# A change to a kernel

A Trainium2 kernel in raw Bass. Each change is traced through the code before it is run; then its result is given, and at the end why.

## The inputs

From the reference program:

~~~python
kernel_name = 'mk_adj_resnorm_d2_adj_r2_d5391d'
_drawn_inputs = setup_inputs
def setup_inputs(seed: int=0):
    np.random.seed(seed)
    _w = jnp.asarray
    def _rec_inputs():
        import jax
        import jax.numpy as jnp
        _gk = jax.random.key(seed)
        x = 7.22e-05 + 1 * jax.random.normal(jax.random.fold_in(_gk, 1), (16, 512, 256), jnp.float32)
        _w = (1.0 + jnp.arange(512, dtype=jnp.float32)) ** (-0.5)
        _w = _w / _w.mean()
        _pij = jnp.clip(0.03125 * _w[:, None] * _w[None, :], 0.0, 1.0)
        _a = jax.random.uniform(jax.random.fold_in(_gk, 2), (16, 512, 512)) < _pij
        adj = _a.astype(jnp.int32)
        return (x, adj)
    x, adj = _rec_inputs()
    def _L0_gnn_setup():
        import jax, jax.numpy as jnp
        import numpy as np
        ALPHA = 0.2
        NEG_INF = -1000000000.0
        key = jax.random.key(seed)
        k1, k2, k3, k4 = jax.random.split(key, 4)
        B, N, IN, OUT = (8, 1024, 256, 32)
        graph_input = jax.random.normal(k1, (B, N, IN), dtype=jnp.float32)
        adj = jax.random.randint(k2, (B, N, N), 0, 2, dtype=jnp.int32)
        W_fc = jax.random.normal(k3, (OUT, IN), dtype=jnp.float32) * (1.0 / np.sqrt(IN))
        W_attn = jax.random.normal(k4, (1, 2 * OUT), dtype=jnp.float32) * (1.0 / np.sqrt(2 * OUT))
        return {'graph_input': graph_input, 'adj': adj, 'W_fc': W_fc, 'W_attn': W_attn}
    _L0_gnn_all = _L0_gnn_setup()
    _L0_gnn_in = {k: v for k, v in _L0_gnn_all.items() if k in ('W_fc', 'W_attn')}
    del _L0_gnn_all
    def _L1_gnn_setup():
        import jax, jax.numpy as jnp
        import numpy as np
        B, N, H, NH = (8, 512, 256, 8)
        DK = H // NH
        key = jax.random.key(seed)
        ks = jax.random.split(key, 6)
        x = jax.random.normal(ks[0], (B, N, H), dtype=jnp.float32)
        adj = jax.random.randint(ks[1], (B, N, N), 0, 2, dtype=jnp.int32)
        adj = jnp.maximum(adj, jnp.eye(N, dtype=jnp.int32)[None])
        s = 1.0 / np.sqrt(H)
        Wq = jax.random.normal(ks[2], (H, H), dtype=jnp.float32) * s
        Wk = jax.random.normal(ks[3], (H, H), dtype=jnp.float32) * s
        Wv = jax.random.normal(ks[4], (H, H), dtype=jnp.float32) * s
        Wg = jax.random.normal(ks[5], (H, 2 * H), dtype=jnp.float32) * (1.0 / np.sqrt(2 * H))
        bg = jnp.zeros((H,), dtype=jnp.float32)
        return {'x': x, 'adj': adj, 'Wq': Wq, 'Wk': Wk, 'Wv': Wv, 'Wg': Wg, 'bg': bg}
    _L1_gnn_all = _L1_gnn_setup()
    _L1_gnn_in = {k: v for k, v in _L1_gnn_all.items() if k in ('Wq', 'Wk', 'Wv', 'Wg', 'bg')}
    del _L1_gnn_all
    return {'x': x, 'adj': adj, 'L0_gnn_W_fc': _L0_gnn_in['W_fc'], 'L0_gnn_W_attn': _L0_gnn_in['W_attn'], 'L1_gnn_Wq': _L1_gnn_in['Wq'], 'L1_gnn_Wk': _L1_gnn_in['Wk'], 'L1_gnn_Wv': _L1_gnn_in['Wv'], 'L1_gnn_Wg': _L1_gnn_in['Wg'], 'L1_gnn_bg': _L1_gnn_in['bg']}
def setup_inputs(seed=0):
    import zlib
    import numpy as np
    out = dict(_drawn_inputs(seed))
    spreads = {'L1_gnn_bg': (0.0, 0.49)}
    factors = {}
    for name, (base, spread) in spreads.items():
        noise = np.random.default_rng([zlib.crc32(name.encode()), seed]).standard_normal(out[name].shape)
        drawn = base * np.exp(spread * noise) if base else spread * noise
        out[name] = jnp.asarray(drawn.astype(out[name].dtype))
    for name, factor in factors.items():
        out[name] = (out[name] * factor).astype(out[name].dtype)
    return out
~~~

## The kernel

This version passes the check below. Parts that the changes do not touch are left out, as marked.

~~~python
from contextlib import ExitStack
import concourse.bass as bass
from concourse import mybir
ALU = mybir.AluOpType
ACT = mybir.ActivationFunctionType
F32 = mybir.dt.float32
F32R = mybir.dt.float32r
BF16 = mybir.dt.bfloat16
I32 = mybir.dt.int32
P = 128
NH = 8
MASKED = -1e30
# ... lines 13 to 15 left out
def two_layer_gat(nc, x, adj, w_fc, w_attn, wq_t, wk_t, wv_t, wg_t, bg, eye, out):
    B, N, H = x.shape
    NT = N // P
    KT = H // P
    DK = H // NH
    HPH = P // DK
    OF = w_fc.shape[0]
    SCALE = float(DK) ** -0.5
# ... lines 24 to 30 stand in the diff
        return qq, j, r, qq // 2 * HPH + j, qq % 2 * 2 + r
    def by_vector(u):
        return u % 4 == 3
    def vector_copies(u):
        return (u + 1) // 4
    def scalar_copies(u):
        return u + 1 - vector_copies(u)
    def wait(eng, sem, value):
        if not (isinstance(value, int) and value <= 0):
            eng.wait_ge(sem, value)
    def hold(eng):
        eng.nop(nofuse=True)
    with ExitStack() as ctx:
        def sb(name, shape, dt=F32):
            return ctx.enter_context(nc.sbuf_tensor(name, shape, dt))
        def sem(name):
            return ctx.enter_context(nc.semaphore(name))
        x_in = sb("x_in", [P, 2, NT, H])
        adj_in = sb("adj_in", [P, NT, N], I32)
        mask_add = sb("mask_add", [P, 2, NT, N], BF16)
        z = sb("z", [P, NT, N])
        z_t = sb("z_t", [P, NT, N])
        hx = sb("hx", [P, NT, H])
        ey = sb("ey", [P, NT, H])
# ... lines 55 to 63 stand in the diff
        recip_b = sb("recip_b", [P, N])
        c_t = sb("c_t", [P, 2, N])
        th = sb("th", [P, KT, N])
        diff = sb("diff", [P, KT, N])
        summ = sb("summ", [P, KT, N])
        y_out = sb("y_out", [P, NT, H])
        w_hi = sb("w_hi", [P, 4, KT, H], F32R)
        w_lo = sb("w_lo", [P, 4, KT, H], F32R)
        w_gc = sb("w_gc", [P, KT, H])
# ... lines 73 to 77 left out
        half_b = sb("half_b", [P, KT])
# ... lines 79 to 90 left out
        stats = sb("stats", [P, 2, NT, 6])
        mean_var = sb("mean_var", [P, 2, NT, 2])
        var_eps = sb("var_eps", [P, 2, NT])
        rstd = sb("rstd", [P, 2, NT])
        neg_mean = sb("neg_mean", [P, NT])
        neg_half = sb("neg_half", [P, NT])
        ps_s = [ctx.enter_context(nc.psum_tensor(f"ps_s{k}", [P, N], F32)) for k in range(2)]
        ps_t = [ctx.enter_context(nc.psum_tensor(f"ps_t{k}", [P, N], F32)) for k in range(2)]
        ps_c = ctx.enter_context(nc.psum_tensor("ps_c", [P, N], F32))
        misc = [ctx.enter_context(nc.psum_tensor(f"misc{k}", [P, N], F32)) for k in range(3)]
# ... lines 101 to 109 left out
        packed = [sem(f"packed{h}") for h in range(NH)]
        stored = sem("stored")
        f_done = sem("f_done")
        mask_done = sem("mask_done")
        f2_rows = sem("f2_rows")
        z_masked = sem("z_masked")
# ... lines 116 to 121 left out
        z_copied = sem("z_copied")
        z_rec_done = sem("z_rec_done")
        agg_done = sem("agg_done")
        h_done = sem("h_done")
        e_done = sem("e_done")
        res_done = sem("res_done")
        y1_done = sem("y1_done")
# ... lines 129 to 131 left out
        x1_done = sem("x1_done")
        x1_turned = sem("x1_turned")
        x1_copied = sem("x1_copied")
        x1_hi_done = sem("x1_hi_done")
        x1_lo_done = sem("x1_lo_done")
        qk_mm = sem("qk_mm")
        qk_hi = sem("qk_hi")
        qk_lo = sem("qk_lo")
        v_mm = sem("v_mm")
        v_done = sem("v_done")
        s_mm = sem("s_mm")
        s_masked = sem("s_masked")
# ... lines 144 to 147 left out
        c_mm = sem("c_mm")
# ... lines 149 to 152 left out
        rec_copied = sem("rec_copied")
        c_done = sem("c_done")
        gate_mm = sem("gate_mm")
        tanh_done = sem("tanh_done")
        ds_done = sem("ds_done")
        u_done = sem("u_done")
        y2_done = sem("y2_done")
        y_turned = sem("y_turned")
        stats2 = sem("stats2")
        aggr2 = sem("aggr2")
        rstd2 = sem("rstd2")
# ... lines 164 to 178 stand in the diff
            sp.dma_start(fc_in, w_fc).then_inc(consts_in, 16)
            sp.dma_start(attn_in[:], w_attn).then_inc(consts_in, 16)
            sp.dma_start(gate_b[:], bg).then_inc(consts_in, 16)
            def load_x(g, par):
                src = x[bass.ds(g, 1)].rearrange("g (t p) i -> p (g t) i", p=P)
                sp.dma_start(x_in[:, par], src).then_inc(x_loaded, 16)
            def load_adj(g):
                src = adj[bass.ds(g, 1)].rearrange("g (t p) m -> p (g t) m", p=P)
                sp.dma_start(adj_in[:], src).then_inc(adj_loaded, 16)
            load_x(0, 0)
            load_adj(0)
            raw = probs_t[:].rearrange("p a h k q -> p (a h k) q")
            for n, w in enumerate((wq_t, wk_t, wv_t)):
                sp.dma_start(raw[:, KT * n:KT * n + KT], w.rearrange("(t p) o -> p t o", p=P)).then_inc(weights_in, 16)
            sp.dma_start(raw[:, 3 * KT:4 * KT], wg_t[H:2 * H].rearrange("(t p) o -> p t o", p=P)).then_inc(weights_in, 16)
            sp.dma_start(w_gc[:], wg_t[0:H].rearrange("(t p) o -> p t o", p=P)).then_inc(weights_in, 16)
# ... lines 195 to 210 stand in the diff
                            sp.wait_ge(qk_lo, 4 * b + 4)
# ... lines 212 to 221 stand in the diff
                            sp.wait_ge(qk_lo, 4 * (b + 1) + 2)
# ... lines 223 to 233 stand in the diff
        def _(pe):
            mm = nc.tensor.matmul
            pe.wait_ge(consts_in, 64)
            for a in range(2):
                last = mm(misc[0][:, a * H:a * H + H], attn_in[:, a:a + 1].to_broadcast([OF, P]), fc_in,
                          start=True, stop=True)
            last.then_inc(wf_mm, 1)
            def scores(b, u):
                qq, j, r, h, qt = unit(u)
# ... lines 243 to 249 stand in the diff
                    if by_vector(u - 2):
                        wait(pe, p_vector, U // 4 * b + vector_copies(u - 2))
                    else:
                        wait(pe, p_scalar, 3 * U // 4 * b + scalar_copies(u - 2))
                else:
                    if by_vector(u - 2 + U):
                        wait(pe, p_vector, U // 4 * (b - 1) + vector_copies(u - 2 + U))
# ... lines 257 to 259 left out
                for kt in range(NT):
                    last = nc.tensor.transpose(ps_t[u % 2][:, kt * P:kt * P + P],
                                               probs[:, u % 2, kt * P:kt * P + P], ident[:])
                last.then_inc(p_turned, 1)
            def attend_v(b, qq, kt):
                half, qh = qq // 2, qq % 2
                if kt == 0:
                    u = qq * Q + Q - 1
                    pe.wait_ge(p_vector, U // 4 * b + vector_copies(u))
                    pe.wait_ge(p_scalar, 3 * U // 4 * b + scalar_copies(u))
                    if qq == 0:
                        pe.wait_ge(v_done, 2 * b + 2)
                    if qh == 0:
                        wait(pe, c_done, 2 * b + half)
                for j in range(HPH):
                    h = half * HPH + j
                    last = mm(ps_c[j * DK:j * DK + DK, qh * 2 * P:qh * 2 * P + 2 * P], v[:, kt, h * DK:h * DK + DK],
                              probs_t[:, qq % 2, j, kt], start=(kt == 0), stop=(kt == NT - 1))
                if kt == NT - 1:
                    last.then_inc(c_mm, 1)
            def recip_rows(b, half, bank):
                pe.wait_ge(rec_wide, 2 * b + half + 1)
                for qt in range(NT):
# ... lines 283 to 293 stand in the diff
                for u in range(U):
                    if attend:
                        scores(b, u)
                    if u >= 2 and attend:
# ... lines 298 to 314 stand in the diff
                        for t in range(NT):
# ... lines 316 to 331 stand in the diff
                        bank = misc[2 - t % 2]
# ... lines 333 to 428 stand in the diff
            run(pe, step)
        @block.vector
        def _(dve):
            vec = nc.vector
            raw = probs_t[:].rearrange("p a h k q -> p (a h k) q")
            vec.memset(neg_half[:], -0.5).then_inc(half_done, 1)
# ... lines 435 to 446 left out
            def node_terms(g, par, t):
                if t == 0:
                    dve.wait_ge(x_loaded, 16 * g + 16)
                for a in range(2):
                    wait(dve, f_done, 2 * NT * g + 2 * t + a - 1)
                    vec.tensor_tensor_reduce(y_out[:, (2 * t + a) % 2], x_in[:, par, t], wf[:, a], 1.0, 0.0,
                                             ALU.mult, ALU.add, f12[:, par, a, t:t + 1]).then_inc(f_done, 1)
            def copy_turned(b, u):
                qq, j, r, h, qt = unit(u)
                dve.wait_ge(p_turned, U * b + u + 1)
                wait(dve, c_mm, 4 * b + qq - 1)
                vec.tensor_copy(probs_t[:, qq % 2, j, :, r * P:r * P + P],
                                ps_t[u % 2][:].rearrange("p (k q) -> p k q", k=NT)).then_inc(p_vector, 1)
            def recip(b, half, par):
                hs = slice(half * HPH, half * HPH + HPH)
                dve.wait_ge(s_exp, U * b + U // 2 * (half + 1))
                vec.tensor_tensor(s_val[:, hs], s_sum[:, hs],
                                  valid[:, par].unsqueeze(1).to_broadcast([P, HPH, NT]), ALU.mult).then_inc(sum_valid, 1)
                dve.wait_ge(sum_valid, 2 * b + half + 1)
                vec.reciprocal(s_rec[:, hs], s_val[:, hs]).then_inc(rec_done, 1)
                dve.wait_ge(rec_done, 2 * b + half + 1)
                wait(dve, rec_rows, 2 * b + half)
                vec.tensor_copy(s_wide[:], s_rec[:, hs].rearrange("p j t -> p t j").unsqueeze(3)
                                .to_broadcast([P, NT, HPH, DK])).then_inc(rec_wide, 1)
            def normalise(b, half):
                dve.wait_ge(c_mm, 4 * b + 2 * half + 2)
                dve.wait_ge(rec_copied, 2 * b + half + 1)
# ... lines 474 to 480 stand in the diff
                if isinstance(b, int) and b == -1:
# ... lines 482 to 501 stand in the diff
                            wait(dve, z_turned, NT * p)
                            dve.wait_ge(f2_rows, p + 1)
                        dve.wait_ge(mask_done, p + 1)
                        hold(dve)
                        vec.tensor_tensor_reduce(z[:, t], misc[0][:], mask_add[:, nxt, t], 1.0, -BIG,
                                                 ALU.add, ALU.max, z_max[:, t:t + 1]).then_inc(z_masked, 1)
                    if u == 2 and post:
                        recip(q, 1, prv)
                    if u == 5 and pre:
                        dve.wait_ge(z_masked, NT * p + NT)
                        vec.scalar_tensor_tensor(z_nmf[:], z_max[:], -1.0, f12[:, nxt, 0], ALU.mult,
                                                 ALU.subtract).then_inc(z_nmf_done, 1)
                        vec.tensor_scalar(valid[:, nxt], z_max[:], MASKED / 10, None, ALU.is_gt).then_inc(z_nmf_done, 1)
                        dve.wait_ge(z_nmf_done, 2 * p + 2)
                        vec.scalar_tensor_tensor(z_bias[:], z_nmf[:], SLOPE, z_nmf[:], ALU.mult,
                                                 ALU.min).then_inc(z_bias_done, 1)
                    if 4 <= u < 8 and pre:
                        t = u - 4
# ... lines 520 to 588 stand in the diff
            fun = nc.scalar.activation
            def copy_turned(b, u):
                qq, j, r, h, qt = unit(u)
                act.wait_ge(p_turned, U * b + u + 1)
                wait(act, c_mm, 4 * b + qq - 1)
                nc.scalar.copy(probs_t[:, qq % 2, j, :, r * P:r * P + P],
                               ps_t[u % 2][:].rearrange("p (k q) -> p k q", k=NT)).then_inc(p_scalar, 1)
            def copy_recip(b, half, bank):
# ... lines 597 to 619 stand in the diff
                            act.wait_ge(z_bias_done, p + 1)
                            wait(act, z_rec_done, p)
# ... lines 622 to 627 stand in the diff
                            wait(act, agg_done, 2 * p)
# ... lines 629 to 672 stand in the diff
        def _(pool):
            gp = nc.gpsimd
            def inverse_std(which, eps, done, base):
                gp.tensor_scalar(var_eps[:, which], mean_var[:, which, :, 1], eps, 1.0, ALU.add,
                                 ALU.mult).then_inc(done, 1)
# ... lines 678 to 684 stand in the diff
                if pre:
                    for t in range(NT):
                        pool.wait_ge(z_masked, NT * p + t + 1)
                        hold(pool)
                        gp.tensor_scalar(z[:, t], z[:, t], f12[:, nxt, 0, t:t + 1], 1.0, ALU.add,
                                         ALU.mult).then_inc(z_added, 1)
# ... lines 691 to 740 left out
~~~

## The check

Each version is built for the chip and then run in the instruction-level simulator with its race detector on. The run must end, and the outputs must be finite and agree with the reference within bounds. A version can fail by a data race, a semaphore race, a deadlock, NaN or inf, wrong values, a read of memory that it has not written, or a refusal by the build. The simulator fills memory that was never written with NaN and refuses most reads of bytes that still belong to an earlier tile.

## Change 1, to the kernel above

~~~diff
--- before.py
+++ after.py
@@ -24,7 +24,7 @@
     U = NH * NT
     Q = U // 4
     PARTS = P // DK
-    PACK = 16 * 2 * PARTS
+    PACK = 16 * PARTS
     assert (N, H, NT, KT, DK, HPH, U, B % 2) == (512, 256, 4, 2, 32, 4, 32, 0)
     def unit(u):
         qq, j, r = u // Q, u % Q // 2, u % 2
@@ -55,9 +55,8 @@
         x1_t = sb("x1_t", [P, 2, KT, N])
         x1_hi = sb("x1_hi", [P, 2, KT, N], F32R)
         x1_lo = sb("x1_lo", [P, 2, KT, N], F32R)
-        stage = sb("stage", [P, 4, 2, N], F32R)
-        q_pack = sb("q_pack", [P, NH, N], F32R)
-        k_pack = sb("k_pack", [P, NH, N], F32R)
+        stage = sb("stage", [P, 8, N], F32R)
+        qk_pack = sb("qk_pack", [P, NH, 2, N], F32R)
         v = sb("v", [P, NT, H])
         probs = sb("probs", [P, 2, N])
         probs_t = sb("probs_t", [P, 2, HPH, NT, 2 * P])
@@ -164,15 +163,15 @@
         applied = sem("applied")
         block = ctx.enter_context(nc.Block())
         def run(eng, step):
-            step(-1, attend=False, pre=True, post=False, ahead=True)
-            step(0, attend=True, pre=True, post=False, ahead=True)
-            with eng.Fori(0, (B - 4) // 2) as i:
-                step(2 * i + 1, attend=True, pre=True, post=True, ahead=True, parity=1)
-                step(2 * i + 2, attend=True, pre=True, post=True, ahead=True, parity=0)
-            step(B - 3, attend=True, pre=True, post=True, ahead=True)
-            step(B - 2, attend=True, pre=True, post=True, ahead=False)
-            step(B - 1, attend=True, pre=False, post=True, ahead=False)
-            step(B, attend=False, pre=False, post=True, ahead=False)
+            def apart(b):
+                step(b, attend=0 <= b < B, pre=b < B - 1, post=1 <= b <= B, late=b >= 2, ahead=b < B - 2)
+            for b in range(-1, 3):
+                apart(b)
+            with eng.Fori(0, (B - 6) // 2) as i:
+                for k in range(2):
+                    step(2 * i + 3 + k, attend=True, pre=True, post=True, late=True, ahead=True, parity=(3 + k) % 2)
+            for b in range(B - 3, B + 2):
+                apart(b)
         @block.sync
         def _(sp):
             sp.dma_start(ident[:], eye).then_inc(consts_in, 16)
@@ -195,16 +194,26 @@
             def pack_head(half, j):
                 h = half * HPH + j
                 rows = slice(j * DK, j * DK + DK)
-                for dst, n, order in ((q_pack, 2 * half, (0, 0, 1, 1)), (k_pack, 2 * half + 1, (0, 1, 0, 1))):
-                    for part, lo in enumerate(order):
-                        sp.dma_start(dst[part * DK:part * DK + DK, h].bitcast(F32),
-                                     stage[rows, n, lo].bitcast(F32)).then_inc(packed[h], 16)
-            def step(b, attend, pre, post, ahead, parity=None):
+                for part in range(PARTS):
+                    q_lo, k_lo = part // 2, part % 2
+                    first, second = 4 * half + q_lo, 4 * half + 2 + k_lo
+                    sp.dma_start(qk_pack[part * DK:part * DK + DK, h].bitcast(F32),
+                                 stage[rows, first:second + 1:second - first].bitcast(F32)).then_inc(packed[h], 16)
+            def step(b, attend, pre, post, late, ahead, parity=None):
                 par = b % 2 if parity is None else parity
                 if ahead:
-                    wait(sp, res_done, b + 1)
+                    wait(sp, res_done, 2 * b + 2)
                     hold(sp)
                     load_x(b + 2, par)
+                if ahead:
+                    wait(sp, mask_done, b + 2)
+                    hold(sp)
+                    load_adj(b + 2)
+                if late:
+                    sp.wait_ge(applied, NT * (b - 1))
+                    hold(sp)
+                    dst = out[bass.ds(b - 2, 1)].rearrange("g (t p) i -> p (g t) i", p=P)
+                    sp.dma_start(dst, y_out[:]).then_inc(stored, 16)
                 if attend:
                     for j in range(HPH):
                         if j == 0:
@@ -212,10 +221,6 @@
                             hold(sp)
                         wait(sp, s_mm, U * (b - 1) + 3 * Q + 2 * j + 2)
                         pack_head(1, j)
-                if ahead:
-                    wait(sp, mask_done, b + 2)
-                    hold(sp)
-                    load_adj(b + 2)
                 if pre:
                     for j in range(HPH):
                         if j == 0:
@@ -223,11 +228,6 @@
                             hold(sp)
                         wait(sp, s_mm, U * b + Q + 2 * j + 2)
                         pack_head(0, j)
-                if post:
-                    sp.wait_ge(applied, NT * b)
-                    hold(sp)
-                    dst = out[bass.ds(b - 1, 1)].rearrange("g (t p) i -> p (g t) i", p=P)
-                    sp.dma_start(dst, y_out[:]).then_inc(stored, 16)
             run(sp, step)
             sp.wait_ge(stored, 16 * B)
         @block.tensor
@@ -243,7 +243,7 @@
                 if qq % 2 == 0 and r == 0:
                     pe.wait_ge(packed[h], PACK * (b + 1))
                 wait(pe, s_exp, U * b + u - 1)
-                mm(ps_s[u % 2][:], q_pack[:, h, qt * P:qt * P + P], k_pack[:, h],
+                mm(ps_s[u % 2][:], qk_pack[:, h, 0, qt * P:qt * P + P], qk_pack[:, h, 1],
                    start=True, stop=True).then_inc(s_mm, 1)
             def turn(b, u):
                 if u >= 2:
@@ -283,11 +283,11 @@
                     last = nc.tensor.transpose(bank[:, qt * P:qt * P + P], s_wide[:, qt].rearrange("p j d -> p (j d)"),
                                                ident[:])
                 last.then_inc(rec_rows, 1)
-            def split_mm(dst, pairs):
+            def split_mm(dst, pairs, start=True, stop=True):
                 for n, (a, c) in enumerate(pairs):
-                    last = mm(dst, a, c, start=(n == 0), stop=(n == len(pairs) - 1))
+                    last = mm(dst, a, c, start=start and n == 0, stop=stop and n == len(pairs) - 1)
                 return last
-            def step(b, attend, pre, post, ahead, parity=None):
+            def step(b, attend, pre, post, late, ahead, parity=None):
                 par = b % 2 if parity is None else parity
                 nxt, prv = 1 - par, 1 - par
                 p, q = b + 1, b - 1
@@ -298,17 +298,13 @@
                         turn(b, u - 2)
                     if u < 2 and post:
                         turn(q, u - 2 + U)
-                    if u >= 14 and u % 8 >= 6 and attend:
-                        attend_v(b, (u - 14) // 8, u % 8 - 6)
-                    if u >= 16 and u % 8 < 2 and attend:
-                        attend_v(b, (u - 14) // 8, u % 8 + 2)
-                    if u < 2 and post:
-                        attend_v(q, 2, u + 2)
-                    if 6 <= u < 10 and post:
-                        attend_v(q, 3, u - 6)
+                    if u >= 12 and u % 8 >= 4 and attend:
+                        attend_v(b, (u - 12) // 8, u % 8 - 4)
+                    if 4 <= u < 8 and post:
+                        attend_v(q, 3, u - 4)
+                    if u == 0 and attend:
+                        pe.wait_ge(qk_lo, 4 * b + 4)
                     if u == 0 and pre:
-                        wait(pe, applied, NT * q)
-                        wait(pe, qk_lo, 4 * p - 1)
                         if isinstance(p, int) and p == 0:
                             pe.wait_ge(wf_done, 1)
                         pe.wait_ge(f_done, 2 * NT * p + 2 * NT)
@@ -316,16 +312,28 @@
                             last = nc.tensor.transpose(misc[0][:, t * P:t * P + P],
                                                        f12[:, nxt, 1, t:t + 1].to_broadcast([P, P]), ident[:])
                         last.then_inc(f2_rows, 1)
-                    if u == 4 and post:
+                    if u == 3 and post:
                         wait(pe, applied, NT * q)
-                        wait(pe, rec_copied, 2 * q + 1)
-                        recip_rows(q, 1, misc[1])
+                        recip_rows(q, 1, misc[2])
+                    if 4 <= u < 8 and attend:
+                        t = u - 4
+                        if t == 0:
+                            wait(pe, applied, NT * q)
+                            pe.wait_ge(x1_lo_done, KT * b + KT)
+                        if t == 2 and pre:
+                            pe.wait_ge(z_masked, NT * p + NT)
+                        rows = slice(t * P, t * P + P)
+                        pairs = [(a[:, par, kt, rows], w[:, 2, kt]) for kt in range(KT)
+                                 for a, w in ((x1_hi, w_hi), (x1_hi, w_lo), (x1_lo, w_hi))]
+                        last = split_mm(misc[1 - t // 2][:, t % 2 * H:t % 2 * H + H], pairs)
+                        if t % 2 == 1:
+                            last.then_inc(v_mm, 1)
                     if 8 <= u < 12 and pre:
                         t = u - 8
-                        if t == 0:
-                            wait(pe, qk_lo, 4 * p)
-                        if t == 1 and post:
+                        if t == 0 and post:
                             pe.wait_ge(rec_copied, 2 * b)
+                        if t == 1 and attend:
+                            pe.wait_ge(v_done, 2 * b + 1)
                         if t >= 2:
                             pe.wait_ge(z_copied, NT * p + t - 1)
                         pe.wait_ge(z_exp, NT * p + t + 1)
@@ -333,96 +341,89 @@
                         for mt in range(NT):
                             last = nc.tensor.transpose(bank[:, mt * P:mt * P + P], z[:, t, mt * P:mt * P + P], ident[:])
                         last.then_inc(z_turned, 1)
-                    if u in (9, 11) and attend:
-                        n = (u - 9) // 2
-                        if n == 0 and pre:
+                    if 11 <= u < 19 and pre:
+                        t = (u - 11) // 2
+                        mts = range(NT)[(u - 11) % 2 * 2:][:2]
+                        if u == 11 and attend:
+                            pe.wait_ge(v_done, 2 * b + 2)
+                        if u == 11 and not attend:
                             pe.wait_ge(z_masked, NT * p + NT)
-                        if n == 0 and not pre:
-                            pe.wait_ge(applied, NT * q)
-                        if n == 1:
-                            pe.wait_ge(v_done, 2 * b + 1)
-                        if n == 0:
-                            pe.wait_ge(x1_lo_done, b + 1)
-                        for s in range(2):
-                            t = 2 * n + s
-                            rows = slice(t * P, t * P + P)
-                            pairs = [(a[:, par, kt, rows], w[:, 2, kt]) for kt in range(KT)
-                                     for a, w in ((x1_hi, w_hi), (x1_hi, w_lo), (x1_lo, w_hi))]
-                            last = split_mm(misc[0][:, s * H:s * H + H], pairs)
-                        last.then_inc(v_mm, 1)
-                    if 12 <= u < 16 and pre:
-                        t = u - 12
-                        if t == 0:
-                            pe.wait_ge(z_copied, NT * p + 3)
-                        if t == 2:
+                        if u == 15:
                             pe.wait_ge(z_copied, NT * p + 4)
-                        bank = misc[2 - t // 2]
-                        for mt in range(NT):
+                        if mts[0] == 0 and t != 2:
+                            pe.wait_ge(z_copied, NT * p + t + 1)
+                        bank = misc[t // 2]
+                        for mt in mts:
                             last = mm(bank[:, t % 2 * H:t % 2 * H + H], z_t[:, mt, t * P:t * P + P], x_in[:, nxt, mt],
                                       start=(mt == 0), stop=(mt == NT - 1))
-                        if t % 2 == 1:
+                        if u in (14, 18):
                             last.then_inc(agg_done, 1)
-                    if u in (17, 19) and post:
-                        oh = (u - 17) // 2
-                        if oh == 0:
-                            if attend:
+                    if u in (16, 19) and post:
+                        oh = (u - 16) // 3
+                        if oh == 0 and not pre:
+                            pe.wait_ge(rec_copied, 2 * b)
+                        if oh == 1:
+                            if pre:
+                                pe.wait_ge(h_done, NT * p + 2)
+                            elif attend:
                                 pe.wait_ge(v_done, 2 * b + 2)
-                            else:
-                                pe.wait_ge(applied, NT * q)
-                            pe.wait_ge(c_done, 2 * b)
-                        elif pre:
-                            pe.wait_ge(h_done, NT * p + 2)
                         cols = slice(oh * P, oh * P + P)
                         pairs = [(w[:, 3, kt, cols], a[:, prv, kt]) for kt in range(KT)
                                  for w, a in ((w_hi, x1_hi), (w_lo, x1_hi), (w_hi, x1_lo))]
-                        pairs += [(w_gc[:, kt, cols], c_t[:, kt]) for kt in range(KT)]
-                        split_mm(misc[2 * oh][:], pairs).then_inc(gate_mm, 1)
-                    if u == 22 and pre:
+                        split_mm(misc[2 - 2 * oh][:], pairs, stop=False)
+                    if u in (17, 20) and post:
+                        oh = (u - 17) // 3
+                        if oh == 0:
+                            pe.wait_ge(c_done, 2 * b)
+                        cols = slice(oh * P, oh * P + P)
+                        pairs = [(w_gc[:, kt, cols], c_t[:, kt]) for kt in range(KT)]
+                        split_mm(misc[2 - 2 * oh][:], pairs, start=False).then_inc(gate_mm, 1)
+                    if u == 22 and attend:
+                        if post:
+                            pe.wait_ge(tanh_done, 2 * q + 1)
+                        recip_rows(b, 0, misc[2])
+                    if u == 24 and pre:
                         for kt in range(KT):
                             if kt == 0:
                                 pe.wait_ge(h_done, NT * p + NT)
                                 pe.wait_ge(x1_done, NT * p + NT)
-                            elif post:
-                                pe.wait_ge(tanh_done, 2 * q + 1)
                             elif attend:
-                                pe.wait_ge(v_done, 2 * b + 2)
+                                pe.wait_ge(rec_copied, 2 * b + 1)
                             for t in range(NT):
-                                last = nc.tensor.transpose(misc[1 - kt][:, t * P:t * P + P],
+                                last = nc.tensor.transpose(misc[1 + kt][:, t * P:t * P + P],
                                                            hx[:, t, kt * P:kt * P + P], ident[:])
                             last.then_inc(x1_turned, 1)
-                    if u == 27 and attend:
-                        if pre:
-                            pe.wait_ge(qk_lo, 4 * p + 2)
-                        else:
-                            pe.wait_ge(rec_copied, 2 * b)
-                        recip_rows(b, 0, misc[1])
-                    if 24 <= u < 28 and pre:
-                        n = u - 24
+                    if 25 <= u < 29 and pre:
+                        n = u - 25
                         if n == 0:
-                            pe.wait_ge(x1_lo_done, p + 1)
+                            pe.wait_ge(x1_lo_done, KT * p + KT)
                             if post:
                                 pe.wait_ge(tanh_done, 2 * q + 2)
+                        if n in (1, 2):
+                            pe.wait_ge(x1_copied, KT * p + n)
                         if n == 3:
                             pe.wait_ge(qk_lo, 4 * p + 1)
                         cols = slice(n // 2 * P, n // 2 * P + P)
                         w0 = n % 2
                         pairs = [(w[:, w0, kt, cols], a[:, nxt, kt]) for kt in range(KT)
                                  for w, a in ((w_hi, x1_hi), (w_lo, x1_hi), (w_hi, x1_lo))]
-                        split_mm(misc[(2, 1, 0, 2)[n]][:], pairs).then_inc(qk_mm, 1)
-                    if u in (28, 29) and post:
-                        n = u - 28
+                        split_mm(misc[n % 3][:], pairs).then_inc(qk_mm, 1)
+                    if u in (29, 30) and post:
+                        n = u - 29
                         if n == 0:
                             pe.wait_ge(y2_done, b)
-                            if pre:
-                                pe.wait_ge(qk_lo, 4 * p + 3)
-                            else:
-                                pe.wait_ge(tanh_done, 2 * q + 1)
-                        elif attend:
+                        if pre:
+                            pe.wait_ge(qk_lo, 4 * p + 2 + n)
+                        elif n == 0 and attend:
+                            pe.wait_ge(v_done, 2 * b + 1)
+                        elif n == 1 and attend:
                             pe.wait_ge(rec_copied, 2 * b + 1)
+                        elif n == 1:
+                            pe.wait_ge(tanh_done, 2 * q + 1)
                         for t in (2 * n, 2 * n + 1):
                             for kt in range(KT):
                                 last = nc.tensor.transpose(
-                                    misc[n][:, t % 2 * H + kt * P:t % 2 * H + kt * P + P],
+                                    misc[1 + n][:, t % 2 * H + kt * P:t % 2 * H + kt * P + P],
                                     summ[:, kt, t * P:t * P + P], ident[:])
                         last.then_inc(y_turned, 1)
             pe.wait_ge(w_lo_done, 4)
@@ -474,7 +475,7 @@
                 wait(dve, gate_mm, 2 * b)
                 wait(dve, ds_done, 2 * b)
                 vec.tensor_tensor(c_t[:, half], ps_c[:], recip_b[:], ALU.mult).then_inc(c_done, 1)
-            def step(b, attend, pre, post, ahead, parity=None):
+            def step(b, attend, pre, post, late, ahead, parity=None):
                 par = b % 2 if parity is None else parity
                 nxt, prv = 1 - par, 1 - par
                 p, q = b + 1, b - 1
@@ -482,20 +483,28 @@
                     for t in range(NT):
                         node_terms(0, 0, t)
                 for u in range(U):
+                    if u >= 3 and by_vector(u - 3) and attend:
+                        copy_turned(b, u - 3)
+                    if u < 3 and by_vector(u - 3 + U) and post:
+                        copy_turned(q, u - 3 + U)
                     if attend:
                         qt = unit(u)[4]
                         dve.wait_ge(s_mm, U * b + u + 1)
                         hold(dve)
                         vec.tensor_tensor_reduce(ps_s[u % 2][:], ps_s[u % 2][:], mask_add[:, par, qt], -SCALE, BIG,
                                                  ALU.add, ALU.min, s_min[:, u:u + 1]).then_inc(s_masked, 1)
-                    if u >= 3 and by_vector(u - 3) and attend:
-                        copy_turned(b, u - 3)
-                    if u < 3 and by_vector(u - 3 + U) and post:
-                        copy_turned(q, u - 3 + U)
-                    if u == 1 and pre:
+                    if u == 0 and pre:
                         dve.wait_ge(adj_loaded, 16 * p + 16)
                         vec.tensor_scalar(mask_add[:, nxt], adj_in[:], 0.0, MASKED,
                                           ALU.is_equal, ALU.mult).then_inc(mask_done, 1)
+                    if u == 1 and late:
+                        wait(dve, stored, 16 * (b - 2))
+                        dve.wait_ge(f_done, 2 * NT * (min(b + 2, B) if isinstance(b, int) else b + 2))
+                        dve.wait_ge(rstd2, 2 * q)
+                        for t in range(NT):
+                            vec.tensor_scalar(y_out[:, t], misc[1 + t // 2][:, t % 2 * H:t % 2 * H + H],
+                                              mean_var[:, 1, t, 0:1], rstd[:, 1, t:t + 1],
+                                              ALU.subtract, ALU.mult).then_inc(applied, 1)
                     if 2 <= u < 6 and pre:
                         t = u - 2
                         if t == 0:
@@ -520,69 +529,66 @@
                         dve.wait_ge(z_added, NT * p + t + 1)
                         vec.scalar_tensor_tensor(z[:, t], z[:, t], SLOPE, z[:, t], ALU.mult,
                                                  ALU.max).then_inc(z_leaky, 1)
+                    if u == 8 and post:
+                        normalise(q, 1)
                     if u == 10 and pre:
                         dve.wait_ge(z_exp, NT * p + NT)
                         vec.reciprocal(z_rec[:], z_sum[:]).then_inc(z_rec_done, 1)
-                    if u == 11 and post:
-                        normalise(q, 1)
-                    if u == 17 and pre:
-                        dve.wait_ge(e_done, p + 1)
-                        dve.wait_ge(h_done, NT * p + NT)
-                        vec.scalar_tensor_tensor(hx[:], hx[:], 0.0, x_in[:, nxt], ALU.max, ALU.add).then_inc(res_done, 1)
-                        dve.wait_ge(res_done, p + 1)
-                        vec.scalar_tensor_tensor(ey[:], ey[:], 1.0, hx[:], ALU.min, ALU.add).then_inc(y1_done, 1)
-                    if u == 18 and pre:
-                        dve.wait_ge(y1_done, p + 1)
-                        for t in range(NT):
+                    if 10 <= u < 14 and ahead:
+                        if u == 10:
+                            wait(dve, stored, 16 * (b - 1))
+                        node_terms(b + 2, par, u - 10)
+                    if u in (16, 20) and pre:
+                        n = (u - 16) // 4
+                        pair = slice(2 * n, 2 * n + 2)
+                        dve.wait_ge(e_done, 2 * p + n + 1)
+                        dve.wait_ge(h_done, NT * p + 2 * n + 2)
+                        vec.scalar_tensor_tensor(hx[:, pair], hx[:, pair], 0.0, x_in[:, nxt, pair],
+                                                 ALU.max, ALU.add).then_inc(res_done, 1)
+                        dve.wait_ge(res_done, 2 * p + n + 1)
+                        vec.scalar_tensor_tensor(ey[:, pair], ey[:, pair], 1.0, hx[:, pair],
+                                                 ALU.min, ALU.add).then_inc(y1_done, 1)
+                    if u in (17, 21) and pre:
+                        n = (u - 17) // 4
+                        dve.wait_ge(y1_done, 2 * p + n + 1)
+                        for t in (2 * n, 2 * n + 1):
                             vec.bn_stats(stats[:, 0, t], ey[:, t]).then_inc(stats1, 1)
                         wait(dve, x1_done, NT * p)
-                        for t in range(NT):
+                        for t in (2 * n, 2 * n + 1):
                             dve.wait_ge(stats1, NT * p + t + 1)
                             hold(dve)
                             vec.bn_aggr(mean_var[:, 0, t], stats[:, 0, t]).then_inc(aggr1, 1)
-                    if u == 21 and post:
+                    if u == 17 and attend:
+                        recip(b, 0, par)
+                    if u == 22 and post:
                         dve.wait_ge(tanh_done, 2 * q + 2)
                         dve.wait_ge(ds_done, 2 * q + 2)
                         vec.scalar_tensor_tensor(diff[:], th[:], 3.0, diff[:], ALU.add, ALU.mult).then_inc(u_done, 1)
                     if u == 24 and pre:
-                        dve.wait_ge(x1_copied, KT * p + KT)
                         if post:
-                            dve.wait_ge(gate_mm, 2 * q)
-                        vec.tensor_copy(x1_hi[:, nxt], x1_t[:, nxt]).then_inc(x1_hi_done, 1)
-                        dve.wait_ge(x1_hi_done, p + 1)
-                        vec.tensor_tensor(x1_lo[:, nxt], x1_t[:, nxt], x1_hi[:, nxt].bitcast(F32),
-                                          ALU.subtract).then_inc(x1_lo_done, 1)
+                            dve.wait_ge(gate_mm, 2 * b)
+                        for kt in range(KT):
+                            dve.wait_ge(x1_turned, KT * p + kt + 1)
+                            vec.tensor_copy(x1_hi[:, nxt, kt], misc[1 + kt][:]).then_inc(x1_hi_done, 1)
+                            dve.wait_ge(x1_hi_done, KT * p + kt + 1)
+                            vec.tensor_tensor(x1_lo[:, nxt, kt], misc[1 + kt][:], x1_hi[:, nxt, kt].bitcast(F32),
+                                              ALU.subtract).then_inc(x1_lo_done, 1)
                     if u == 24 and attend:
-                        recip(b, 0, par)
-                    if u in (20, 22, 25, 30) and ahead:
-                        t = (20, 22, 25, 30).index(u)
-                        if t == 0:
-                            wait(dve, stored, 16 * q)
-                        node_terms(b + 2, par, t)
-                    if 26 <= u < 30 and pre:
-                        n = u - 26
+                        normalise(b, 0)
+                    if 27 <= u < 31 and pre:
+                        n = u - 27
                         dve.wait_ge(qk_hi, 4 * p + n + 1)
-                        vec.tensor_tensor(stage[:, n, 1], misc[(2, 1, 0, 2)[n]][:], stage[:, n, 0].bitcast(F32),
+                        vec.tensor_tensor(stage[:, 2 * n + 1], misc[n % 3][:], stage[:, 2 * n].bitcast(F32),
                                           ALU.subtract).then_inc(qk_lo, 1)
-                    if u == 28 and attend:
-                        normalise(b, 0)
-                    if u == 30 and post:
-                        for t in range(NT):
-                            dve.wait_ge(y_turned, 2 * q + t // 2 + 1)
-                            vec.bn_stats(stats[:, 1, t], misc[t // 2][:, t % 2 * H:t % 2 * H + H]).then_inc(stats2, 1)
-                        for t in range(NT):
+                    if u in (30, 31) and post:
+                        n = u - 30
+                        dve.wait_ge(y_turned, 2 * q + n + 1)
+                        for t in (2 * n, 2 * n + 1):
+                            vec.bn_stats(stats[:, 1, t], misc[1 + n][:, t % 2 * H:t % 2 * H + H]).then_inc(stats2, 1)
+                        for t in (2 * n, 2 * n + 1):
                             dve.wait_ge(stats2, NT * q + t + 1)
                             hold(dve)
                             vec.bn_aggr(mean_var[:, 1, t], stats[:, 1, t]).then_inc(aggr2, 1)
-                    if u == 31 and post:
-                        wait(dve, stored, 16 * q)
-                        if ahead:
-                            dve.wait_ge(f_done, 2 * NT * (b + 3))
-                        dve.wait_ge(rstd2, 2 * q + 2)
-                        for t in range(NT):
-                            vec.tensor_scalar(y_out[:, t], misc[t // 2][:, t % 2 * H:t % 2 * H + H],
-                                              mean_var[:, 1, t, 0:1], rstd[:, 1, t:t + 1],
-                                              ALU.subtract, ALU.mult).then_inc(applied, 1)
             run(dve, step)
         @block.scalar
         def _(act):
@@ -597,23 +603,23 @@
                 act.wait_ge(rec_rows, 2 * b + half + 1)
                 wait(act, c_done, 2 * b + half)
                 nc.scalar.copy(recip_b[:], bank[:]).then_inc(rec_copied, 1)
-            def step(b, attend, pre, post, ahead, parity=None):
+            def step(b, attend, pre, post, late, ahead, parity=None):
                 par = b % 2 if parity is None else parity
                 nxt = 1 - par
                 p, q = b + 1, b - 1
                 for u in range(U):
+                    if u >= 3 and not by_vector(u - 3) and attend:
+                        copy_turned(b, u - 3)
+                    if u < 3 and not by_vector(u - 3 + U) and post:
+                        copy_turned(q, u - 3 + U)
                     if attend:
                         qq, j, r, h, qt = unit(u)
                         wait(act, p_turned, U * b + u - 1)
                         act.wait_ge(s_masked, U * b + u + 1)
                         fun(probs[:, u % 2], ps_s[u % 2][:], ACT.Exp, bias=s_min[:, u:u + 1], scale=-1.0,
                             accum_out=s_sum[:, h, qt:qt + 1]).then_inc(s_exp, 1)
-                    if u >= 3 and not by_vector(u - 3) and attend:
-                        copy_turned(b, u - 3)
-                    if u < 3 and not by_vector(u - 3 + U) and post:
-                        copy_turned(q, u - 3 + U)
-                    if u == 5 and post:
-                        copy_recip(q, 1, misc[1])
+                    if u == 4 and post:
+                        copy_recip(q, 1, misc[2])
                     if 6 <= u < 10 and pre:
                         t = u - 6
                         if t == 0:
@@ -622,6 +628,13 @@
                         act.wait_ge(z_leaky, NT * p + t + 1)
                         fun(z[:, t], z[:, t], ACT.Exp, bias=z_bias[:, t:t + 1],
                             accum_out=z_sum[:, t:t + 1]).then_inc(z_exp, 1)
+                    if u in (8, 9) and attend:
+                        n = u - 8
+                        if n == 0:
+                            wait(act, c_mm, 4 * b)
+                        act.wait_ge(v_mm, 2 * b + n + 1)
+                        nc.scalar.copy(v[:, 2 * n:2 * n + 2],
+                                       misc[1 - n][:].rearrange("p (t i) -> p t i", t=2)).then_inc(v_done, 1)
                     if 9 <= u < 13 and pre:
                         t = u - 9
                         if t == 0:
@@ -629,44 +642,37 @@
                         act.wait_ge(z_turned, NT * p + t + 1)
                         nc.scalar.copy(z_t[:, :, t * P:t * P + P],
                                        misc[2 - t % 2][:].rearrange("p (m n) -> p m n", m=NT)).then_inc(z_copied, 1)
-                    if u in (10, 12) and attend:
-                        n = (u - 10) // 2
-                        if n == 0:
-                            wait(act, c_mm, 4 * b)
-                        act.wait_ge(v_mm, 2 * b + n + 1)
-                        nc.scalar.copy(v[:, 2 * n:2 * n + 2],
-                                       misc[0][:].rearrange("p (t i) -> p t i", t=2)).then_inc(v_done, 1)
-                    if u in (14, 16) and pre:
-                        n = (u - 14) // 2
+                    if u in (15, 19) and pre:
+                        n = (u - 15) // 4
+                        pair = slice(2 * n, 2 * n + 2)
                         act.wait_ge(agg_done, 2 * p + n + 1)
                         act.wait_ge(z_rec_done, p + 1)
                         wait(act, x1_turned, KT * p)
                         for t in (2 * n, 2 * n + 1):
-                            fun(hx[:, t], misc[2 - n][:, t % 2 * H:t % 2 * H + H], ACT.Identity,
+                            fun(hx[:, t], misc[n][:, t % 2 * H:t % 2 * H + H], ACT.Identity,
                                 scale=z_rec[:, t:t + 1]).then_inc(h_done, 1)
-                        if n == 1:
-                            act.wait_ge(h_done, NT * p + NT)
-                            wait(act, x1_done, NT * p)
-                            fun(ey[:], hx[:], ACT.Exp).then_inc(e_done, 1)
-                    if u in (18, 20) and post:
-                        oh = (u - 18) // 2
+                        act.wait_ge(h_done, NT * p + 2 * n + 2)
+                        wait(act, x1_done, NT * p)
+                        fun(ey[:, pair], hx[:, pair], ACT.Exp).then_inc(e_done, 1)
+                    if u in (18, 21) and post:
+                        oh = (u - 18) // 3
                         act.wait_ge(gate_mm, 2 * q + oh + 1)
                         wait(act, u_done, q)
-                        fun(th[:, oh], misc[2 * oh][:], ACT.Tanh, bias=half_b[:, oh:oh + 1],
+                        fun(th[:, oh], misc[2 - 2 * oh][:], ACT.Tanh, bias=half_b[:, oh:oh + 1],
                             scale=0.5).then_inc(tanh_done, 1)
-                    if u == 23 and pre:
+                    if u == 23 and attend:
+                        copy_recip(b, 0, misc[2])
+                    if u == 24 and pre:
                         for kt in range(KT):
                             act.wait_ge(x1_turned, KT * p + kt + 1)
                             if post:
                                 act.wait_ge(ds_done, 2 * b)
-                            nc.scalar.copy(x1_t[:, nxt, kt], misc[1 - kt][:]).then_inc(x1_copied, 1)
-                    if 25 <= u < 29 and pre:
-                        n = u - 25
+                            nc.scalar.copy(x1_t[:, nxt, kt], misc[1 + kt][:]).then_inc(x1_copied, 1)
+                    if 26 <= u < 30 and pre:
+                        n = u - 26
                         act.wait_ge(qk_mm, 4 * p + n + 1)
                         wait(act, s_mm, U * b + (Q if n < 2 else 3 * Q))
-                        nc.scalar.copy(stage[:, n, 0], misc[(2, 1, 0, 2)[n]][:]).then_inc(qk_hi, 1)
-                    if u == 28 and attend:
-                        copy_recip(b, 0, misc[1])
+                        nc.scalar.copy(stage[:, 2 * n], misc[n % 3][:]).then_inc(qk_hi, 1)
             act.wait_ge(half_done, 2)
             run(act, step)
         @block.gpsimd
@@ -678,7 +684,7 @@
                 pool.wait_ge(done, base + 1)
                 gp.tensor_tensor(rstd[:, which], var_eps[:, which], neg_half[:], ALU.pow).then_inc(done, 1)
             pool.wait_ge(half_done, 2)
-            def step(b, attend, pre, post, ahead, parity=None):
+            def step(b, attend, pre, post, late, ahead, parity=None):
                 par = b % 2 if parity is None else parity
                 nxt, prv = 1 - par, 1 - par
                 p, q = b + 1, b - 1
~~~

### Trace

**1. Hunks, in order.**
- `PACK` becomes 16·4 = 64.
- `stage` becomes [P,8,N]; `q_pack` and `k_pack` merge into `qk_pack`.
- `run` gains `late` and runs steps −1..B+1.
- SP: new `pack_head`; `load_adj` and the store move ahead of the packs; the store is for batch b−2.
- PE: operands come from `qk_pack`; `attend_v`, v, aggregation, gate, x1, qk and y work is rescheduled over `misc[0..2]`.
- DVE: copies precede the score mask; the adjacency mask moves to u=0; apply moves to u=1 of the next step; residual, stats and x1 split are in pieces; x1 hi/lo read PSUM.
- ACT: matching moves; `e_done` counts 2 per batch.
- Pool: signature only is printed as changed.

**2. Packing.** Index n is q0, k0, q1, k1 (`w0 = n % 2`, `cols` by `n // 2`). ACT writes `stage[:, 2 * n]`, DVE writes `2 * n + 1`. For half 1, part 1: q_lo=0, k_lo=1, first=4, second=7, slice 4:8:3 = {4,7} = q-hi, k-lo. Part 2: first=5, second=6, step 1 = {5,6}. The steps lie in 1..3 and always select two rows. The old orders (0,0,1,1) and (0,1,0,1) are reproduced. Four DMAs × 16 = 64 match `PACK`. Source and destination are both [32,2,512].

Could `stage` be rewritten while a pack reads it? ACT waits for `s_mm` U·b+8 (n<2) or U·b+24. PE passes `packed[h]` for heads 0–3 by u=6 and heads 4–7 by u=22, so both counts close it.

**3. Trip structure, B=16.** Separate steps are −1,0,1,2; five loop trips cover 3..12 with parity 1,0; then 13..17. Apply in step b handles batch b−2: `rstd2 >= 2q` is batches 0..b−2. After it `applied` = 4(b−1), exactly SP's wait. Step 17 gives 64 and the sixteenth store. `f_done` is capped by `min(b + 2, B)`: at b=15 it asks for 16 batches, which exist.

`y_out`: step 2 applies, SP stores batch 0, and `node_terms(4)` waits for `stored` 16·1 at u=10. SP reaches that store after `mask_done` 4, given at DVE u=0. No cycle follows.

**4. x and adj loads.** `res_done` is now two per batch. `load_x(b+2)` waits for 2b+2, meaning batch b is finished; aggregation's reads precede through `h_done`. `load_adj(b+2)` waits for `mask_done` b+2.

**5. `attend_v`.** qq=0,1,2 run at u=12–15, 20–23, 28–31; qq=3 at u=4–7 of the next step. Unit 7 is copied by DVE at u=10, unit 31 at u=2. Copying unit 16 at u=19 needs `c_mm` 4b+1, given at u=15. `ps_c` reuse at u=12 needs `c_done` 2b (DVE u=8); at u=28 it needs 2b+1 (DVE u=24). `normalise(b,0)` takes the ACT copy at u=23, PE rows at u=22 and `recip` at u=17. Every producer comes earlier than its consumer.

**6. PSUM banks, middle step.**
- u=0, `misc[0]`: the last user was qk n=3; `qk_lo` 4b+4 covers it.
- u=3, `misc[2]`: `applied` NT·q covers the previous y reads. The DVE apply at u=1 needs only scores 0 and 1 of PE's work in this step.
- u=4–7, v: `misc[1]` under `applied`; `misc[0]` under `z_masked`.
- u=8–11: `misc[2]` under `rec_copied` 2b, `misc[1]` under `v_done` 2b+1, then `z_copied`.
- u=11–18: `misc[0]` under `v_done` 2b+2; `misc[1]` under `z_copied` 4.
- u=16/17 gate in `misc[2]`: the u=15 `z_copied` wait covers it; u=19/20 in `misc[0]`: `h_done` NT·p+2.
- u=22 `misc[2]`: `tanh_done` 2q+1.
- u=24 `misc[1]`, `misc[2]`: `h_done` and `rec_copied` 2b+1.
- u=25–28, banks 0,1,2,0: `tanh_done`, `x1_copied` 1 and 2 with `x1_lo_done`, then `qk_lo` 4p+1.
- u=29/30, `misc[1]`, `misc[2]`: `qk_lo` 4p+2 and 4p+3.

The gate group is split by `stop=False` and `start=False`; nothing else starts a group in its bank between the two parts. Aggregation groups in one bank are sequential, so a later `start` meets only finished sums.

**7. Ends.** b=−1 has no v; u=11 waits for `z_masked`. b=0 skips `applied`, and `misc[1]`, `misc[2]` are covered by `qk_lo` 4. b=15: y waits for `v_done` and `rec_copied`. b=16: gate oh=1 in `misc[0]` has no direct wait, but step 15's `y2_done` should follow `u_done`, which follows `tanh_done`. The Pool line joining `u_done` to `y2_done` is left out.

**8. Mask moved to u=0.** Does `mask_add[:, nxt]` overwrite what score mask (q,31) still reads? Formerly u=1 implied `s_exp` U·b, hence that mask was done. Now `s_mm` U·b+1 implies only unit 30. Both instructions are on VectorE, one strict FIFO, with mask (b,0) between. The Trainium skill says an operation normally starts after the pipe empties, and its stated same-engine hazard is read-after-write. An earlier read against a later write in that queue is therefore expected to be harmless, though no semaphore orders it.

**9. x1 split from PSUM.** DVE does `vec.tensor_copy(x1_hi[:, nxt, kt], misc[1 + kt][:])` and the subtraction after `x1_turned`; ACT does `nc.scalar.copy(x1_t[:, nxt, kt], misc[1 + kt][:])` after the same count. Neither waits for the other. Both only read, so values cannot depend on order by data flow. On silicon, the Trainium skill's PSUM page counts ScalarE read against VectorE read on one bank × quadrant as a collision. That is a real hazard; whether the race detector reports unordered reads is not established by the printed lines. PE's rewrites wait for both readers: `x1_lo_done` for DVE, `x1_copied` for ACT.

`x1_hi[nxt]` still feeds the gate for q; `gate_mm` 2b closes that. `x1_t[nxt]` is freed by `ds_done` 2b.

**10. Halved residual.** Pair n uses `e_done` 2p+n+1 (ACT u=15, 19) and `h_done` 2n+2; DVE reads at u=16, 20. ACT's `ey` overwrite waits for `x1_done` NT·p. The in-place `hx` write follows the exponential through `e_done`. Statistics wait for `y1_done` 2p+n+1. Pool's remaining waits are left out.

**11. Queue order for deadlock.** PE u=9 needs ACT's v copy at u=8, which needs scores 8 and turn 6, both issued. PE u=28 needs DVE u=27, from ACT u=26, from PE u=25. PE u=0 needs DVE u=30 of the previous step, from ACT u=29, from PE u=28. No cycle appears.

**12. Weighing.** Layout, counts and bank reuse close. The riskiest access is the concurrent ACT/DVE read of `misc[1 + kt]`: a PSUM bank conflict if reads alone are reported, otherwise harmless, with `x1_lo_done` and `x1_copied` guarding the next write. The u=0 mask write is second. The forecast is a pass, with a data race as the main alternative.

Verdict before the run: it passes the check (chance of passing: 66 in 100).

### Result

The version failed with a data race.

~~~text
PsumBankConflict: PSUM bank conflict (core 0): Activation READ(misc1) and the earlier DVE READ(misc1) both use PSUM bank 6, partitions 0-31, and nothing orders them: the earlier instruction is DVE instruction #73 and engine Activation is only synchronized with DVE instructions through #72.
Prior Instruction I-5023 : DVE TensorCopy wait:S[x1_turned]>=1 out=[dt.float32r@x1_hi_set:[[2048, 128], [1, 512]]] in=[dt.float32@misc1_set:[[512, 128], [1, 512]]]  update:S[x1_hi_done]++1
Current Instruction I-7363 : ACT TensorCopy wait:S[x1_turned]>=1 out=[dt.float32@x1_t_set:[[2048, 128], [1, 512]]] in=[dt.float32@misc1_set:[[512, 128], [1, 512]]]  update:S[x1_copied]++1
~~~

## Trying a fix

Step 9 found this fault. Its unordered reads are `I-5023`, VectorE's `x1_hi` copy (DVE #73), and `I-7363`, ScalarE's `x1_t` copy: both wait for `x1_turned>=1` and use PSUM bank 6. This repair is to order ScalarE behind both VectorE reads of each half, `kt=1` included; `x1_lo_done` marks the second.

~~~diff
--- before.py
+++ after.py
@@ -666,4 +666,5 @@
                         for kt in range(KT):
                             act.wait_ge(x1_turned, KT * p + kt + 1)
+                            act.wait_ge(x1_lo_done, KT * p + kt + 1)
                             if post:
                                 act.wait_ge(ds_done, 2 * b)
~~~

`x1_lo_done` reaches `KT * p + kt + 1` only after both VectorE reads of `misc[1 + kt]`, so ScalarE's copy follows them for either half. VectorE's split never waits for `x1_copied`, and `rec_copied` comes from ScalarE at u=23, so no cycle appears. PE still waits for `x1_copied` before reusing each bank. The remaining risk is a later fault hidden by this early stop, above all in the rescheduled banks or unprinted Pool waits. Chance of passing: 84 in 100.

The patched version failed with a data race.

~~~text
RaceCondition: Single-core race (core 0)
WRITE(mask_add) without proper synchronization with prior op READ(mask_add) which is DVE instruction #207, but this WRITE is only synchronized with DVE instructions through #205.
Prior Instruction I-5253 : DVE TENSOR_TENSOR_REDUCE_ADD_MIN out=[dt.float32@ps_s1_set:[[512, 128], [1, 512]], dt.float32@s_min_set+31:[[32, 128], [1, 1]]] in=[dt.float32@ps_s1_set:[[512, 128], [1, 512]], dt.bfloat16@mask_add_set+1536:[[4096, 128], [1, 512]], 300000000000000000000000000000000000000, -0.1767766952966369] isa_opcode=174 verify=True op_name=TENSOR_TENSOR_REDUCE_ADD_MIN rd1_en=True subdim=0 shape=CustomDveShape.TTSS imm2=0.0 row=3 perf_max=0 stateful=False 
[cut]
~~~

### A second try, on top of the first

The first fault is gone and one that it hid shows, doubted in step 8. The message, cut after its prior instruction, names DVE #207: unit 31 of batch 0 (`s_min_set+31`) reads `mask_add_set+1536`, slot 0, tile 3. Step 1 writes that slot with `mask_add[:, nxt]`, ordered only through #205. The change moved this write from u=1 to u=0. At u=1 `s_mm` 32b+2 required `s_exp` 32b, hence unit 31's mask; at u=0 `s_mm` 32b+1 requires only `s_exp` 32b-1, unit 30's. The repair must order the write behind unit 31's read. `s_masked` at `U * b + 1` covers it and unit 0's mask already queued, so no issued increment stays uncounted, and the early placement survives. Other moved VectorE rewrites have semaphore chains.

~~~diff
--- before.py
+++ after.py
@@ -495,4 +495,6 @@
                                                  ALU.add, ALU.min, s_min[:, u:u + 1]).then_inc(s_masked, 1)
                     if u == 0 and pre:
+                        if post:
+                            dve.wait_ge(s_masked, U * b + 1)
                         dve.wait_ge(adj_loaded, 16 * p + 16)
                         vec.tensor_scalar(mask_add[:, nxt], adj_in[:], 0.0, MASKED,
~~~

Both masks up to `U * b + 1` are queued on VectorE before the wait, so it must end, and unit 31's read then precedes the write. The next `s_masked` increment comes after the wait in that queue, so it cannot race. Steps -1 and 0 need no wait: no score has read the slot that they fill. Bank reuse and the other rewrites close in the printed code; a third fault in later steps or behind unprinted Pool lines remains possible. Chance of passing: 82 in 100.

The patched version passed the check.

The run confirms both orders on the simulator; the patched version was not run on a chip. This patch cures the second fault by ordering `mask_add`'s write after unit 31's read. Waiting for unit 0's mask too orders more than the reported pair. The first patch takes away only an overlap of reads that the PSUM rule forbids; VectorE could wait for ScalarE instead. "Other moved VectorE rewrites have semaphore chains" rests for `mean_var` partly on left-out Pool lines.

## Why change 1 failed

The Trainium skill's PSUM page forbids two engines one bank × quadrant at once, reads included. Before the change VectorE waited for `x1_copied` and read `x1_t`. On a chip, overlapping ScalarE and VectorE reads were measured ending in status 1004, with mostly wrong data.

The second rule: the race detector does not take VectorE's queue order as ordering a compute instruction's write after an earlier one's read; a wait or an explicit drain must. The mask's place at u=1 supplied that.

The trace in hindsight. Step 9 found the exact pair, then left it open: "whether the race detector reports unordered reads is not established by the printed lines". The PSUM page that the step cites includes reads against reads, so "Both only read" could not clear it. The removed lines `dve.wait_ge(x1_copied, KT * p + KT)` and `x1_t[:, nxt]` as VectorE's input showed what had kept the engines apart.

Step 12's "otherwise harmless" also contradicts step 9's "That is a real hazard": colliding readers can get wrong data.

Step 8 saw that the moved write of `mask_add` had lost its semaphore order, but let the queue order clear it. The second run reported exactly that pair, and the patched version, which adds the wait, passed. The runs do not show whether a chip would be harmed by it; the step's queue-order argument remains an expectation there.

To carry over. When an edit lets two engines access one PSUM bank in the same quadrant, as by moving a VectorE input from an SBUF copy to the bank that ScalarE copies from, check that semaphores order the two accesses; waiting on the same producer does not, and read against read still collides. When an edit moves a compute instruction's write earlier in VectorE's queue, recount which wait or drain still orders it after VectorE's own last read; the check does not accept queue order for it.
